# Tail of the output stage: the last pair of batches is added and stored one batch at a time, from two DMA queues

A Trainium2 kernel in raw Bass, reviewed for correctness before it was run.

## The reference

~~~python
import numpy as np
import jax
import jax.numpy as jnp
def _softmax(x, axis=-1):
    return jax.nn.softmax(x, axis=axis)
def _gelu(x):
    return jax.nn.gelu(x, approximate=True)
def _silu(x):
    return jax.nn.silu(x)
def _sigmoid(x):
    return jax.nn.sigmoid(x)
def _layernorm(x, axis=-1, eps=1e-05):
    m = jnp.mean(x, axis=axis, keepdims=True)
    v = jnp.var(x, axis=axis, keepdims=True)
    return (x - m) / jnp.sqrt(v + eps)
def _scatter_add(tgt, idx, src, axis=0):
    return tgt.at[idx].add(src)
def _segment_sum(src, seg, n):
    return jax.ops.segment_sum(src, seg, n)
kernel_name = 'mk_flamingo_gated_d1_seqx_r4_4a05f3'
def setup_inputs(seed: int=0):
    np.random.seed(seed)
    _w = jnp.asarray
    def _rec_inputs():
        import jax
        import jax.numpy as jnp
        _rk = jax.random.key(seed)
        x = -0.0002928 + 1 * jax.random.normal(jax.random.fold_in(_rk, 1), (16, 100, 256), jnp.float32)
        _lenS = 100 - jax.random.randint(jax.random.fold_in(_rk, 7), (16,), 0, max(1, 100 // 4) + 1, jnp.int32)
        _lenS2 = 361 - jax.random.randint(jax.random.fold_in(_rk, 8), (16,), 0, max(1, 361 // 4) + 1, jnp.int32)
        _ctx_1024P = jax.random.normal(jax.random.fold_in(_rk, 11), (16, 16, 256), jnp.float32)
        _ctx_1024c = jax.random.dirichlet(jax.random.fold_in(_rk, 511), 0.3 * jnp.ones((16,), jnp.float32), (16, 361))
        _ctx_1024t = jnp.einsum('bsk,bkd->bsd', _ctx_1024c, _ctx_1024P)
        _ctx_1024t = _ctx_1024t * jax.lax.rsqrt(jnp.mean(jnp.square(_ctx_1024t)) + 1e-12) * 0.953939
        ctx_1024 = -1.39393e-06 + 0.999914 * (_ctx_1024t + 0.3 * jax.random.normal(jax.random.fold_in(_rk, 611), (16, 361, 256), jnp.float32))
        _g = jax.random.normal(jax.random.fold_in(_rk, 9001), (2, 1), jnp.float32)
        _g = jnp.sign(_g) * jnp.maximum(jnp.abs(_g), 1.0) + (_g == 0) * 1.0
        g_xattn = _g[0]
        g_ffn = _g[1]
        return (x, ctx_1024, g_xattn, g_ffn)
    x, ctx_1024, g_xattn, g_ffn = _rec_inputs()
    def _L0_xattn_setup():
        import jax, jax.numpy as jnp
        import numpy as np
        D_MODEL = 256
        N_HEADS = 16
        D_HEAD = D_MODEL // N_HEADS
        key = jax.random.key(seed)
        ks = jax.random.split(key, 11)
        B, T = (2, 512)
        s = 1.0 / np.sqrt(D_MODEL)
        return {'query': jax.random.normal(ks[0], (B, T, D_MODEL), dtype=jnp.float32), 'key': jax.random.normal(ks[1], (B, T, D_MODEL), dtype=jnp.float32), 'value': jax.random.normal(ks[2], (B, T, D_MODEL), dtype=jnp.float32), 'Wq': jax.random.normal(ks[3], (D_MODEL, D_MODEL), dtype=jnp.float32) * s, 'bq': jnp.zeros((D_MODEL,), dtype=jnp.float32), 'Wk': jax.random.normal(ks[4], (D_MODEL, D_MODEL), dtype=jnp.float32) * s, 'bk': jnp.zeros((D_MODEL,), dtype=jnp.float32), 'Wv': jax.random.normal(ks[5], (D_MODEL, D_MODEL), dtype=jnp.float32) * s, 'bv': jnp.zeros((D_MODEL,), dtype=jnp.float32), 'Wh': jax.random.normal(ks[6], (D_MODEL, D_MODEL), dtype=jnp.float32) * s, 'bh': jnp.zeros((D_MODEL,), dtype=jnp.float32)}
    _L0_xattn_all = _L0_xattn_setup()
    _L0_xattn_in = {k: v for k, v in _L0_xattn_all.items() if k in ('Wq', 'bq', 'Wk', 'bk', 'Wv', 'bv', 'Wh', 'bh')}
    del _L0_xattn_all
    def _L0_ffn_setup():
        import jax, jax.numpy as jnp
        import numpy as np
        B, S, D, F, E, R, K = (1, 128, 256, 1024, 8, 16, 2)
        SCALING = 32.0 / 16.0
        EPS = 1e-06
        def _forward(x, norm_w, w1, w3, w2, gate_w, a1, b1, a3, b3, a2, b2):
            Bq, Sq, Dq = x.shape
            nx = x * jax.lax.rsqrt(jnp.mean(x * x, axis=-1, keepdims=True) + EPS) * norm_w
            t = nx.reshape(-1, Dq)
            probs = jax.nn.softmax(t @ gate_w.T, axis=-1)
            topw, topi = jax.lax.top_k(probs, K)
            topw = topw / jnp.sum(topw, axis=-1, keepdims=True)
            weights = jnp.sum(jax.nn.one_hot(topi, E, dtype=t.dtype) * topw[..., None], axis=1)
            base1 = t @ w1.T
            base3 = t @ w3.T
            h1 = base1[None] + SCALING * jnp.einsum('etr,efr->etf', jnp.einsum('td,erd->etr', t, a1), b1)
            h3 = base3[None] + SCALING * jnp.einsum('etr,efr->etf', jnp.einsum('td,erd->etr', t, a3), b3)
            act = jax.nn.silu(h1) * h3
            out_e = jnp.einsum('etf,df->etd', act, w2) + SCALING * jnp.einsum('etr,edr->etd', jnp.einsum('etf,erf->etr', act, a2), b2)
            out = jnp.einsum('te,etd->td', weights, out_e)
            return out.reshape(Bq, Sq, Dq)
        key = jax.random.key(seed)
        ks = jax.random.split(key, 12)
        w = lambda k, shape: jax.random.normal(k, shape, dtype=jnp.float32) * 0.02
        return {'x': jax.random.normal(ks[0], (B, S, D), dtype=jnp.float32), 'norm_w': jnp.ones((D,), jnp.float32), 'w1': w(ks[1], (F, D)), 'w3': w(ks[2], (F, D)), 'w2': w(ks[3], (D, F)), 'gate_w': w(ks[4], (E, D)), 'a1': w(ks[5], (E, R, D)), 'b1': w(ks[6], (E, F, R)), 'a3': w(ks[7], (E, R, D)), 'b3': w(ks[8], (E, F, R)), 'a2': w(ks[9], (E, R, F)), 'b2': w(ks[10], (E, D, R))}
    _L0_ffn_all = _L0_ffn_setup()
    _L0_ffn_in = {k: v for k, v in _L0_ffn_all.items() if k in ('norm_w', 'w1', 'w3', 'w2', 'gate_w', 'a1', 'b1', 'a3', 'b3', 'a2', 'b2')}
    del _L0_ffn_all
    return {'x': x, 'ctx_1024': ctx_1024, 'g_xattn': g_xattn, 'g_ffn': g_ffn, 'L0_xattn_Wq': _L0_xattn_in['Wq'], 'L0_xattn_bq': _L0_xattn_in['bq'], 'L0_xattn_Wk': _L0_xattn_in['Wk'], 'L0_xattn_bk': _L0_xattn_in['bk'], 'L0_xattn_Wv': _L0_xattn_in['Wv'], 'L0_xattn_bv': _L0_xattn_in['bv'], 'L0_xattn_Wh': _L0_xattn_in['Wh'], 'L0_xattn_bh': _L0_xattn_in['bh'], 'L0_ffn_norm_w': _L0_ffn_in['norm_w'], 'L0_ffn_w1': _L0_ffn_in['w1'], 'L0_ffn_w3': _L0_ffn_in['w3'], 'L0_ffn_w2': _L0_ffn_in['w2'], 'L0_ffn_gate_w': _L0_ffn_in['gate_w'], 'L0_ffn_a1': _L0_ffn_in['a1'], 'L0_ffn_b1': _L0_ffn_in['b1'], 'L0_ffn_a3': _L0_ffn_in['a3'], 'L0_ffn_b3': _L0_ffn_in['b3'], 'L0_ffn_a2': _L0_ffn_in['a2'], 'L0_ffn_b2': _L0_ffn_in['b2']}
def reference(x, ctx_1024, g_xattn, g_ffn, L0_xattn_Wq, L0_xattn_bq, L0_xattn_Wk, L0_xattn_bk, L0_xattn_Wv, L0_xattn_bv, L0_xattn_Wh, L0_xattn_bh, L0_ffn_norm_w, L0_ffn_w1, L0_ffn_w3, L0_ffn_w2, L0_ffn_gate_w, L0_ffn_a1, L0_ffn_b1, L0_ffn_a3, L0_ffn_b3, L0_ffn_a2, L0_ffn_b2):
    import jax
    import jax.numpy as jnp
    def _L0_xattn_ref(query, key, value, Wq, bq, Wk, bk, Wv, bv, Wh, bh):
        import jax, jax.numpy as jnp
        import numpy as np
        D_MODEL = 256
        N_HEADS = 16
        D_HEAD = D_MODEL // N_HEADS
        B, T_src, _ = query.shape
        T_dst = key.shape[1]
        Q = query @ Wq.T + bq
        K = key @ Wk.T + bk
        V = value @ Wv.T + bv
        Q = Q.reshape(B, T_src, N_HEADS, D_HEAD).transpose(0, 2, 1, 3)
        K = K.reshape(B, T_dst, N_HEADS, D_HEAD).transpose(0, 2, 1, 3)
        V = V.reshape(B, T_dst, N_HEADS, D_HEAD).transpose(0, 2, 1, 3)
        dot = jnp.einsum('bhsd,bhtd->bhst', Q, K) / np.sqrt(D_HEAD)
        scores = jax.nn.softmax(dot, axis=-1)
        out = jnp.einsum('bhst,bhtd->bhsd', scores, V)
        out = out.reshape(B, T_src, D_MODEL)
        return out @ Wh.T + bh
    def _L0_ffn_ref(x, norm_w, w1, w3, w2, gate_w, a1, b1, a3, b3, a2, b2):
        import jax, jax.numpy as jnp
        import numpy as np
        B, S, D, F, E, R, K = (1, 128, 256, 1024, 8, 16, 2)
        SCALING = 32.0 / 16.0
        EPS = 1e-06
        def _forward(x, norm_w, w1, w3, w2, gate_w, a1, b1, a3, b3, a2, b2):
            Bq, Sq, Dq = x.shape
            nx = x * jax.lax.rsqrt(jnp.mean(x * x, axis=-1, keepdims=True) + EPS) * norm_w
            t = nx.reshape(-1, Dq)
            probs = jax.nn.softmax(t @ gate_w.T, axis=-1)
            topw, topi = jax.lax.top_k(probs, K)
            topw = topw / jnp.sum(topw, axis=-1, keepdims=True)
            weights = jnp.sum(jax.nn.one_hot(topi, E, dtype=t.dtype) * topw[..., None], axis=1)
            base1 = t @ w1.T
            base3 = t @ w3.T
            h1 = base1[None] + SCALING * jnp.einsum('etr,efr->etf', jnp.einsum('td,erd->etr', t, a1), b1)
            h3 = base3[None] + SCALING * jnp.einsum('etr,efr->etf', jnp.einsum('td,erd->etr', t, a3), b3)
            act = jax.nn.silu(h1) * h3
            out_e = jnp.einsum('etf,df->etd', act, w2) + SCALING * jnp.einsum('etr,edr->etd', jnp.einsum('etf,erf->etr', act, a2), b2)
            out = jnp.einsum('te,etd->td', weights, out_e)
            return out.reshape(Bq, Sq, Dq)
        return _forward(x, norm_w, w1, w3, w2, gate_w, a1, b1, a3, b3, a2, b2)
    x = x + jnp.tanh(g_xattn[0]) * _L0_xattn_ref(_layernorm(x, axis=-1), ctx_1024, ctx_1024, L0_xattn_Wq, L0_xattn_bq, L0_xattn_Wk, L0_xattn_bk, L0_xattn_Wv, L0_xattn_bv, L0_xattn_Wh, L0_xattn_bh)
    x = x + jnp.tanh(g_ffn[0]) * _L0_ffn_ref(_layernorm(x, axis=-1), L0_ffn_norm_w, L0_ffn_w1, L0_ffn_w3, L0_ffn_w2, L0_ffn_gate_w, L0_ffn_a1, L0_ffn_b1, L0_ffn_a3, L0_ffn_b3, L0_ffn_a2, L0_ffn_b2)
    return x
_drawn_inputs = setup_inputs
def setup_inputs(seed=0):
    import zlib
    import numpy as np
    out = dict(_drawn_inputs(seed))
    spreads = {'L0_xattn_bq': (0.0, 0.494),
     'L0_xattn_bk': (0.0, 0.8),
     'L0_xattn_bv': (0.0, 0.1),
     'L0_xattn_bh': (0.0, 0.1),
     'L0_ffn_norm_w': (1.0, 0.6)}
    factors = {'L0_ffn_gate_w': 8.0,
     'L0_ffn_a1': 8.0,
     'L0_ffn_b1': 8.0,
     'L0_ffn_a3': 8.0,
     'L0_ffn_b3': 8.0,
     'L0_ffn_a2': 8.0,
     'L0_ffn_b2': 8.0}
    for name, (base, spread) in spreads.items():
        noise = np.random.default_rng([zlib.crc32(name.encode()), seed]).standard_normal(out[name].shape)
        drawn = base * np.exp(spread * noise) if base else spread * noise
        out[name] = jnp.asarray(drawn.astype(out[name].dtype))
    for name, factor in factors.items():
        out[name] = (out[name] * factor).astype(out[name].dtype)
    return out
~~~

## The kernel before

This version passed the check below.

Parts that the change does not touch are left out, as marked.

~~~python
from contextlib import ExitStack
import concourse.bass as bass
from concourse import mybir
ALU = mybir.AluOpType
ACT = mybir.ActivationFunctionType
F32 = mybir.dt.float32
F32R = mybir.dt.float32r
U32 = mybir.dt.uint32
I32 = mybir.dt.int32
AX = mybir.AxisListType
B, S, D = 16, 100, 256
T, TP = 361, 362
H, DH = 16, 16
KT = D // 128
NQ = 4
T0 = [0, 121, 241]
TW = [121, 120, 120]
NT = len(T0)
UN = NQ * NT
VW = DH + 1
CS = 4 * S
NC = B // 4
E_, R, F = 8, 16, 1024
FT = F // 128
ER = E_ * R
LN_EPS, RMS_EPS = 1e-5, 1e-6
def spread(ap, axis, n):
    return ap.broadcast_to([n if i == axis else w for i, w in enumerate(ap.shape)])
def program(nc, x, ctxT, g_x, g_f, wqT, bq, wkT, bk, wvT, bv, whT, bh,
            norm_w, w1T, w3T, w2T, agT, b1T, b3T, a2T, b2T, out):
    es = ExitStack()
    with es:
        sb = lambda n, s, d=F32: es.enter_context(nc.sbuf_tensor(n, s, d))
        sem = lambda n: es.enter_context(nc.semaphore(n))
        o_dram = nc.dram_tensor("o_dram", [B, H * S, DH], F32, kind="Internal").ap()
        v_dram = nc.dram_tensor("v_dram", [H * S, DH], F32, kind="Internal").ap()
        q_dram = nc.dram_tensor("q_dram", [2, 128, NC, 4 * KT * S], F32, kind="Internal").ap()
# ... lines 38 to 66 left out
        with ExitStack() as early:
            sb0 = lambda n, s, d=F32: early.enter_context(nc.sbuf_tensor(n, s, d))
# ... lines 69 to 74 left out
        with ExitStack() as whole:
            w1, w3, b1s, b3s, a2 = [whole.enter_context(nc.sbuf_tensor(n, sh, F32)) for n, sh in shapes[0:5]]
            whole.enter_context(nc.sbuf_tensor("ag_gap", shapes[5][1], F32))
            ag, w2 = [whole.enter_context(nc.sbuf_tensor(n, sh, F32)) for n, sh in shapes[5:7]]
# ... lines 79 to 83 left out
        sba = lambda n, s, d=F32: mid.enter_context(nc.sbuf_tensor(n, s, d))
# ... lines 85 to 88 left out
        KS, QS = [None] * 3, [None] * 3
# ... lines 90 to 131 left out
        with ExitStack() as half:
            zt = half.enter_context(nc.sbuf_tensor("zt", [ER, 2, CS], F32))
# ... lines 134 to 139 left out
        ps = [es.enter_context(nc.psum_tensor(f"bank{i}", [128, 512], F32)) for i in range(8)]
# ... lines 141 to 149 left out
        LAST = NC * FT - 1
        TERMS = ((0, 0), (1, 0), (0, 1))
# ... lines 152 to 159 left out
        names = ("wq_in wk_in wv_in w_in sm_in cr_a cr_b exp_ok xo xi zero craw_ok ident_ok st0 st1 st2 st3 rstd_ok nmr_ok xb_ok xn_ok xn1_ok xnT_t xnT_ok ones va_ok "
                 "q_mm q_h q_l tg_ok bh_ok tbh_ok wkv_h wkv_l ctx_ha ctx_h ctx_l pe_k act_kh dve_kl pe_v act_v "
                 "pe_cT act_c pe_s dve_s pe_st act_e pe_pv act_o pe_oT dve_rz dve_on pe_onT dve_ot pe_y dve_x1 done "
                 "fw_in fw2_in iota_ok erow_s erow_ok tgf_ok g0 g1 nw a_w p_w a_tx pe_t1 a_tth d_ttl pe_g d_lg d_max d_idx d_dm d_ix d_w silu_ok a_th "
                 "nm_ok pe_u a_uh d_ul pe_ix d_mk p_md pe_w d_wb d_u0 p_u1 pe_h1 pe_h3 a_sil d_hb d_aw a_awh p_awl d_aws a_sh p_sl d_al "
                 "pe_z d_zt d_zm pe_fy pe_b2 a_fo d_fo pe_out f_out").split()
        m = {n: sem("s_" + n) for n in names}
        QD = 6 * 16
# ... lines 168 to 173 left out
        qst = [sem(f"s_qst{i}") for i in range(3)]
        x_in = [sem(f"s_x_in{i}") for i in range(NC)]
        ctx_in = [sem(f"s_ctx_in{i}") for i in range(2)]
        q_out = [sem(f"s_q_out{i}") for i in range(2)]
# ... lines 178 to 181 left out
        def wait(eng, name, value):
            s = m[name] if isinstance(name, str) else name
            if isinstance(value, int) and value <= 0:
                return
            eng.wait_ge(s, value)
        STEPS = range(-2, B + 2)
# ... lines 188 to 194 left out
        def _(sp):
            def x_load(c):
                sp.dma_start(xs[:, 4 * c:4 * c + 4, :], x[4 * c:4 * c + 4].rearrange("b s d -> s b d")).then_inc(x_in[c], 16)
            sp.dma_start(xs[:, 0:2, :], x[0:2].rearrange("b s d -> s b d")).then_inc(x_in[0], 16)
            sp.dma_start(wq[:], wqT).then_inc(m["wq_in"], 16)
            sp.dma_start(bqs[:], bq).then_inc(m["wq_in"], 16)
# ... lines 201 to 224 left out
                            sp.dma_start(QS[0][row + DH * odd:row + DH * odd + DH, :, odd, :, :].rearrange("p g j s -> p g (j s)").bitcast(F32),
                                         src[odd][:, :, 0, 0:KT * S]).then_inc(qs0, 16)
                    for g in range(1, 4):
                        k_stack(0, g)
                    sp.wait_ge(m["q_l"], 2 * KT)
                    for hl in range(2):
                        sp.dma_start(q_dram[hl, :, 0, KT * S:], qn[:, 0, hl, 1:].rearrange("p b j s -> p (b j s)").bitcast(F32)).then_inc(q_out[0], 16)
                if i == -1:
                    sp.wait_ge(m["q_l"], 3 * KT)
                    for hl in range(2):
                        sp.dma_start(q_dram[hl, :, 1, :], qn[:, 1, hl].rearrange("p b j s -> p (b j s)").bitcast(F32)).then_inc(q_out[1], 16)
                    sp.wait_ge(m["act_kh"], KT * 2)
                    for g in range(2):
                        k_stack(1, g)
                    for g in range(2, 4):
                        k_stack(1, g)
                    sp.dma_start(v_dram.rearrange("(h s) d -> h s d", h=H), spread(bv.rearrange("(h o d) -> h o d", h=H, o=1), 1, S)).then_inc(m["w_in"], 16)
                    sp.dma_start(wh[:], whT).then_inc(m["w_in"], 16)
                if has_k(i) and i >= 0:
                    wait(sp, "pe_st", i * UN)
                    sp.wait_ge(m["pe_s"], i * H + H)
                    sp.wait_ge(m["act_kh"], KT * (i + 3))
                    k_stack(i + 2, 0)
                if has_k(i) and i >= 0:
                    for g in range(1, 4):
                        k_stack(i + 2, g)
                if has_o(i):
                    wait(sp, "dve_on", i)
                    sp.dma_start(o_dram[i - 1].rearrange("(h s) d -> s h d", h=H), on[:]).then_inc(m["xo"], 16)
                if i == 0:
                    sp.wait_ge(m["w_in"], 2 * 16)
                    sp.dma_start(xr[:], v_dram.rearrange("(r c) d -> r (c d)", c=H)).then_inc(m["xi"], 16)
                if has_o(i):
                    wait(sp, "xo", 16 * i)
                    wait(sp, "pe_onT", i)
                    sp.dma_start(xr[:], o_dram[i - 1].rearrange("(r c) d -> r (c d)", c=H)).then_inc(m["xi"], 16)
            second_halves = ((w1[:, :, hi_half], w1T[:, :, hi_half]), (w3[:, :, hi_half], w3T[:, :, hi_half]), (b1s[:, hi_half], b1T[:, hi_half]),
                             (b3s[:, hi_half], b3T[:, hi_half]), (a2[:, hi_f], a2T[:, hi_f]), (w2[:, hi_f], w2T[:, hi_f]))
            for i in STEPS:
                body(i)
                if i == B - 1:
                    for dst, src in second_halves:
                        sp.dma_start(dst, src).then_inc(m["fw2_in"], 16)
            for b in range(0, B, 2):
                sp.wait_ge(m["f_out"], b // 2 + 1)
                sp.dma_start(out[b:b + 2].rearrange("b s d -> s b d"), xs[:, b:b + 2, :]).then_inc(m["done"], 16)
            sp.wait_ge(m["done"], 16 * (B // 2))
        @block.gpsimd
        def _(pool):
            nc.gpsimd.memset(ident[:], 0.0).then_inc(m["ident_ok"], 1)
            pool.wait_ge(m["ident_ok"], 1)
            nc.gpsimd.affine_select(out=ident[:], in_=ident[:], compare_op=ALU.not_equal, fill=1.0, base=0,
                                    pattern=[[-1, 128]], channel_multiplier=1).then_inc(m["ident_ok"], 1)
            nc.gpsimd.iota(erow_i[:], pattern=[[0, 1]], base=0, channel_multiplier=1).then_inc(m["iota_ok"], 1)
            for n in range(3):
                nc.gpsimd.memset(QS[n][:].bitcast(F32), 0.0).then_inc(m["zero"], 1)
            def low_w(w):
                pool.wait_ge(m["wkv_h"], w + 1)
                nc.gpsimd.tensor_tensor(wkv[:, w, 1], wst[:, w], wkv[:, w, 0].bitcast(F32), ALU.subtract).then_inc(m["wkv_l"], 1)
            def ctx_low(b):
                if b == 1:
                    pool.wait_ge(m["ctx_ha"], 1)
                else:
                    pool.wait_ge(m["ctx_h"], b if b else 1)
                nc.gpsimd.tensor_tensor(cth[:, b % 2, 1], craw[:, b % 2], cth[:, b % 2, 0].bitcast(F32), ALU.subtract).then_inc(m["ctx_l"], 1)
            def q_load(b, row, hl):
                src = q_dram[hl].rearrange("(g o p) c s -> o p g c s", g=4, o=2)[:, :, :, b // 4, b % 4 * KT * S:(b % 4 + 1) * KT * S]
                for odd in range(2):
                    pool.dma_start(QS[b % 3][row + DH * odd:row + DH * odd + DH, :, odd, :, :].rearrange("p g j s -> p g (j s)").bitcast(F32),
                                   src[odd]).then_inc(qst[b % 3], 16)
            def ctx_load(b):
                wait(pool, "ctx_l", b - 1)
                pool.dma_start(craw[:, b % 2, :, 0:T], ctxT[b]).then_inc(ctx_sw[b % 2], 16)
            def k_stack_low(b, g0=0, g1=4):
                pool.wait_ge(m["dve_kl"], KT * b + KT)
                for g in range(g0, g1):
                    pool.dma_start(KS[b % 3][64:96, g, :, :].rearrange("p j t -> p (j t)").bitcast(F32),
                                   kn[32 * g:32 * g + 32, b % 2, 1, :, :].rearrange("p j t -> p (j t)").bitcast(F32)).then_inc(klst[b % 3][g], 16)
            late = ((w1[:, :, lo_half], w1T[:, :, lo_half]), (w3[:, :, lo_half], w3T[:, :, lo_half]), (w2[:, lo_f], w2T[:, lo_f]),
                    (b1s[:, lo_half], b1T[:, lo_half]), (b3s[:, lo_half], b3T[:, lo_half]), (a2[:, lo_f], a2T[:, lo_f]), (ag[:], agT), (b2s[:], b2T))
            def late_load(n):
                if n == 0:
                    pool.wait_ge(q_out[0], 64)
                    pool.wait_ge(q_out[1], 64)
                dst, src = late[n]
                pool.dma_start(dst, src).then_inc(m["fw_in"], 16)
            ctx_low(0)
            low_w(0)
            low_w(1)
            k_stack_low(0, 0, 2)
            pool.wait_ge(m["zero"], 3)
            pool.wait_ge(q_first, 32)
# ... lines 317 to 323 left out
            def body(i):
# ... lines 325 to 334 left out
                if 2 <= i <= B - 3:
                    pool.wait_ge(m["xn_ok"], B - 2)
                    pool.wait_ge(m["tbh_ok"], 1)
                    for b in range(i - 2, B if i == B - 3 else i - 1):
                        nc.gpsimd.tensor_tensor(xs[:, b, :], xs[:, b, :], tbh[:], ALU.add).then_inc(m["xb_ok"], 1)
                if i >= 0 and has_k(i):
                    wait(pool, "pe_st", i * UN)
# ... lines 342 to 359 left out
            def second_u(n, low):
                pool.wait_ge(m["p_md"], n + 1)
                if low:
                    pool.wait_ge(m["d_ul"], 2 * n + 2)
                else:
                    pool.wait_ge(m["a_uh"], 2 * n + 2)
                nc.gpsimd.tensor_tensor((uth, utl)[low][n % 2][:, 2:4], (uTh, uTl)[low][:].bitcast(F32),
                                        spread(md[:].rearrange("p (o s) -> p o s", o=1), 1, 2), ALU.mult).then_inc(m["p_u1"], 1)
            def slot_low(g, slot):
                pool.wait_ge(m["a_awh"], 2 * g + slot + 1)
# ... lines 370 to 397 left out
        def _(act):
            act.dma_start(xs[:, 2:4, :], x[2:4].rearrange("b s d -> s b d")).then_inc(x_half, 16)
            act.dma_start(wst[:, 0], wkT).then_inc(m["wk_in"], 16)
            act.dma_start(craw[:, 0, :, 0:T], ctxT[0]).then_inc(ctx_in[0], 16)
# ... lines 402 to 473 left out
            for b in range(2, 4):
                nc.scalar.activation(xn[:, b, :], xs[:, b, :], ACT.Identity, bias=nmr[:, b:b + 1], scale=rstd[:, b:b + 1]).then_inc(m["xn1_ok"], 1)
            turned(0)
            turned(1)
# ... lines 478 to 522 left out
            def normed_x(n, k):
                b = 4 * n + k
                act.wait_ge(m["nw"], 13 if n < 2 else 26)
                wait(act, "pe_t1", 2 * n)
                nc.scalar.activation(tx[:, k], xs[:, b, :], ACT.Identity, bias=nms[:, b:b + 1], scale=scl[:, b:b + 1]).then_inc(m["a_tx"], 1)
            def tokens_high(n, j):
                act.wait_ge(m["pe_t1"], 2 * n + j + 1)
# ... lines 530 to 556 left out
            def body(i):
# ... lines 558 to 586 left out
                if i == 0:
                    q_store(2)
                    act.wait_ge(m["sm_in"], 4 * 16)
                    nc.scalar.activation(tgx[:], gx[:], ACT.Tanh).then_inc(m["tg_ok"], 1)
                    nc.scalar.activation(tgf[:], gf[:], ACT.Tanh).then_inc(m["tgf_ok"], 1)
                if i == 1:
                    q_store(3)
# ... lines 594 to 637 left out
                expo(B - 1, 5)
                expo(B - 1, 6)
                expo(B - 1, 7)
                expo(B - 1, 8)
                expo(B - 1, 9)
                halves_of_weight(0)
                expo(B - 1, 10)
                expo(B - 1, 11)
                nc.scalar.activation(warm_s[:], nmr[:, 0:1], ACT.Silu).then_inc(m["silu_ok"], 1)
            for i in range(0, B - 2):
                body(i)
            late_step()
            last_step()
            act.wait_ge(m["pe_pv"], B * UN)
            act.wait_ge(m["pe_oT"], B - 1)
            nc.scalar.activation(osb[:].rearrange("p q s -> p (q s)"), pO[:, 0:CS], ACT.Copy).then_inc(m["act_o"], 1)
            for g in range(NC * FT):
                c, f = g // FT, g % FT
                more = c + 1 < NC
                silu(g, 0)
                if c == 0 and 1 <= f < 4:
                    w_high(5 + 2 * f)
                    w_high(6 + 2 * f)
                if more and f < 2:
                    normed_x(c + 1, 2 * f)
                    normed_x(c + 1, 2 * f + 1)
                if more and f == 4:
                    halves_of_weight(c + 1)
                if c and f == 1:
                    out_half(c - 1)
                if g:
                    slot_high(g, 0)
                silu(g, 1)
                if g == 0:
                    slot_high(g, 0)
                slot_high(g, 1)
                if g < LAST:
                    sum_high(g)
                if more and f == 2:
                    tokens_high(c + 1, 0)
                    tokens_high(c + 1, 1)
                if more and f == 4:
                    u_high(c + 1, 0)
                    u_high(c + 1, 1)
            out_half(NC - 1)
        @block.vector
        def _(dve):
            nc.vector.memset(nmax[:], 0.0).then_inc(m["nm_ok"], 1)
            nc.vector.memset(va[:, :, :, :, DH:VW], 1.0).then_inc(m["va_ok"], 1)
            nc.vector.memset(craw[:, :, :, T:TP], 0.0).then_inc(m["craw_ok"], 1)
            nc.vector.memset(KS[0][96:97].bitcast(F32), 1.0).then_inc(m["ones"], 1)
            def ctx_high(b):
                if b == 0:
                    dve.wait_ge(ctx_in[0], 16)
                else:
                    dve.wait_ge(ctx_sw[b % 2], 16 * (b // 2))
                    dve.wait_ge(m["pe_v"], NT * (b - 1))
                nc.vector.tensor_copy(cth[:, b % 2, 0], craw[:, b % 2]).then_inc(m["ctx_h"], 1)
            def stat(c):
                dve.wait_ge(x_in[c], 16)
                for b in range(4 * c, 4 * c + 4):
                    if b == 2:
                        dve.wait_ge(x_half, 16)
                    nc.vector.bn_stats(stats[:, b, :], xs[:, b, :]).then_inc(m["st0"], 1)
            def spread_of(n, b0, b1):
                dve.wait_ge(m["st0"], b1)
                for b in range(b0, b1):
                    nc.vector.bn_aggr(mv[:, b, :], stats[:, b, :]).then_inc(m["st1"], 1)
                dve.wait_ge(m["st1"], b1)
                nc.vector.tensor_scalar(rv[:, b0:b1], mv[:, b0:b1, 1], LN_EPS, None, ALU.add).then_inc(m["st2"], 1)
                dve.wait_ge(m["st2"], n + 1)
                nc.vector.reciprocal(rv[:, b0:b1], rv[:, b0:b1]).then_inc(m["st3"], 1)
            def shift_of(n, b0, b1):
                dve.wait_ge(m["rstd_ok"], n + 1)
                nc.vector.scalar_tensor_tensor(nmr[:, b0:b1], mv[:, b0:b1, 0], -1.0, rstd[:, b0:b1], ALU.mult, ALU.mult).then_inc(m["nmr_ok"], 1)
                dve.wait_ge(m["nmr_ok"], n + 1)
            def normed(b0, b1):
                for b in range(b0, b1):
                    nc.vector.tensor_scalar(xn[:, b % 8, :], xs[:, b, :], rstd[:, b:b + 1], nmr[:, b:b + 1],
                                            ALU.mult, ALU.add).then_inc(m["xn_ok"], 1)
            def q_low(c, j, r=slice(0, 4)):
                dve.wait_ge(m["q_h"], c * KT + j + 1)
                nc.vector.scalar_tensor_tensor(qn[:, c % 2, 1, r, j, :], pT[j][:, r.start * S:r.stop * S].rearrange("p (b s) -> p b s", b=r.stop - r.start),
                                               bqs[:, j:j + 1], qn[:, c % 2, 0, r, j, :].bitcast(F32),
                                               ALU.add, ALU.subtract).then_inc(m["q_l"], 1)
            def k_low(b, j):
                dve.wait_ge(m["act_kh"], KT * b + j + 1)
                if j == 0 and b > 1:
                    for g in range(4):
                        wait(dve, klst[(b - 2) % 3][g], stacked(16, b - 2, (b - 2) % 3))
                nc.vector.scalar_tensor_tensor(kn[:, b % 2, 1, j, :], pP[(1, 0)[j]][:, 0:TP], bks[:, j:j + 1],
                                               kn[:, b % 2, 0, j, :].bitcast(F32), ALU.add, ALU.subtract).then_inc(m["dve_kl"], 1)
            def variance(b):
                dve.wait_ge(m["dve_x1"], b + 1)
                nc.vector.bn_stats(stats[:, b, :], xs[:, b, :]).then_inc(m["g0"], 1)
                dve.wait_ge(m["g0"], b + 1)
                nc.vector.bn_aggr(mv[:, b, :], stats[:, b, :]).then_inc(m["g1"], 1)
            def root(group, k):
                r = slice(group * (B // 2), (group + 1) * (B // 2))
                if k:
                    wait(dve, "nw", 13 * group + k)
                else:
                    wait(dve, "g1", (group + 1) * (B // 2))
                if k == 0:
                    last = nc.vector.tensor_scalar(tmpv[:, r], mv[:, r, 1], 1.0 + RMS_EPS, RMS_EPS * LN_EPS, ALU.mult, ALU.add)
                elif k == 1:
                    last = nc.vector.tensor_scalar(gi[:, r], tmpv[:, r].bitcast(I32), 1, None, ALU.logical_shift_right)
                elif k == 2:
                    last = nc.vector.tensor_scalar(scl[:, r].bitcast(I32), gi[:, r], -1.0, float(0x5F3759DF), ALU.mult, ALU.add)
                elif k == 12:
                    last = nc.vector.scalar_tensor_tensor(nms[:, r], mv[:, r, 0], -1.0, scl[:, r], ALU.mult, ALU.mult)
                elif k % 3 == 0:
                    last = nc.vector.tensor_tensor(rt[:, r], tmpv[:, r], scl[:, r], ALU.mult)
                elif k % 3 == 1:
                    last = nc.vector.scalar_tensor_tensor(rt[:, r], rt[:, r], -0.5, scl[:, r], ALU.mult, ALU.mult)
                else:
                    last = nc.vector.scalar_tensor_tensor(scl[:, r], rt[:, r], 1.5, scl[:, r], ALU.add, ALU.mult)
                last.then_inc(m["nw"], 1)
            def tokens_low(n, j):
                dve.wait_ge(m["a_tth"], 2 * n + j + 1)
                bank = pX[n][j]
                nc.vector.scalar_tensor_tensor(ttl[n % 2][:, j], bank[:, 0:CS], nw[:, j:j + 1], tth[n % 2][:, j].bitcast(F32),
                                               ALU.mult, ALU.subtract).then_inc(m["d_ttl"], 1)
            def logits(n):
                dve.wait_ge(m["pe_g"], n + 1)
                nc.vector.tensor_reduce(lg[:], bG[n][0:S, 0:8 * E_].rearrange("p (b h e) -> p b e h", b=4, h=2), AX.X, ALU.add).then_inc(m["d_lg"], 1)
            def best_two(n):
                dve.wait_ge(m["d_lg"], n + 1)
# ... lines 766 to 779 left out
            def weights_of_two(n):
                dve.wait_ge(m["pe_w"], n + 1)
                for slot, half in ((0, 0.5), (1, -0.5)):
                    nc.vector.tensor_scalar(wbT[n % 2][:, slot], bW[n][:, 0:CS], half, 0.5, ALU.mult, ALU.add).then_inc(m["d_wb"], 1)
            def u_low(n, a):
                dve.wait_ge(m["a_uh"], 2 * n + a + 1)
                nc.vector.tensor_tensor(uTl[:, a], bU[n][a][:, 0:CS], uTh[:, a].bitcast(F32), ALU.subtract).then_inc(m["d_ul"], 1)
            def masks(n):
                dve.wait_ge(m["pe_ix"], n + 1)
                for slot in range(2):
                    nc.vector.tensor_scalar(mk[n % 2][:, slot], bI[n][slot][:, 0:CS], erow[:, 0:1], 2.0,
                                            ALU.is_equal, ALU.mult).then_inc(m["d_mk"], 1)
            def first_u(n, low):
                dve.wait_ge(m["d_mk"], 2 * n + 2)
                dve.wait_ge(m["d_ul"], 2 * n + 2)
                nc.vector.tensor_tensor((uth, utl)[low][n % 2][:, 0:2], (uTh, uTl)[low][:].bitcast(F32),
                                        spread(mk[n % 2][:, 0:1], 1, 2), ALU.mult).then_inc(m["d_u0"], 1)
            def second(n):
                dve.wait_ge(m["d_mk"], 2 * n + 2)
                nc.vector.tensor_tensor(md[:], mk[n % 2][:, 1], mk[n % 2][:, 0], ALU.subtract).then_inc(m["p_md"], 1)
            def second_u(n, low):
                dve.wait_ge(m["p_md"], n + 1)
                dve.wait_ge(m["d_ul"], 2 * n + 2)
                nc.vector.tensor_tensor((uth, utl)[low][n % 2][:, 2:4], (uTh, uTl)[low][:].bitcast(F32),
                                        spread(md[:].rearrange("p (o s) -> p o s", o=1), 1, 2), ALU.mult).then_inc(m["p_u1"], 1)
            def gated(g, slot):
                n = 2 * g + slot
# ... lines 807 to 809 left out
                wait(dve, "p_awl", n - 1)
                nc.vector.tensor_tensor(hb[:, slot], sil[:, slot], pU[1][:, 0:CS], ALU.mult).then_inc(m["d_hb"], 1)
            def weighted(g, slot):
                n = 2 * g + slot
                dve.wait_ge(m["d_hb"], n + 1)
                if g % FT == 0 and slot == 0:
                    dve.wait_ge(m["d_wb"], 2 * (g // FT) + 2)
                nc.vector.tensor_tensor(hb[:, slot], hb[:, slot], wbT[g // FT % 2][:, slot], ALU.mult).then_inc(m["d_aw"], 1)
            def summed(g):
                dve.wait_ge(m["d_aw"], 2 * g + 2)
                wait(dve, "a_sh", g)
                wait(dve, "p_sl", g)
                nc.vector.tensor_tensor(aws[:], hb[:, 0], hb[:, 1], ALU.add).then_inc(m["d_aws"], 1)
            def slot_low_last():
                dve.wait_ge(m["a_awh"], 2 * LAST + 2)
                dve.wait_ge(m["pe_z"], LAST - 1)
                nc.vector.tensor_tensor(awl[:, LAST % 2, 1], hb[:, 1], awh[:, LAST % 2, 1].bitcast(F32), ALU.subtract).then_inc(m["d_al"], 1)
            def low_rank_last(slot):
                dve.wait_ge(m["pe_z"], LAST + slot + 1)
                dve.wait_ge(m["pe_out"], 2 * (NC - 1))
                nc.vector.tensor_tensor(zt[:, slot], pZ[slot][:, 0:CS], mk[(NC - 1) % 2][:, slot], ALU.mult).then_inc(m["d_zt"], 1)
            def low_rank(c):
                dve.wait_ge(m["pe_z"], FT * (c + 1))
                wait(dve, "pe_out", 2 * c)
                for slot in range(2):
                    nc.vector.tensor_tensor(zt[:, slot], pZ[slot][:, 0:CS], mk[c % 2][:, slot], ALU.mult).then_inc(m["d_zt"], 1)
                dve.wait_ge(m["d_zt"], 2 * c + 2)
                wait(dve, "pe_b2", 2 * c)
                nc.vector.tensor_tensor(zm[:], zt[:, 0], zt[:, 1], ALU.add).then_inc(m["d_zm"], 1)
            def out_half(c):
                dve.wait_ge(m["pe_b2"], 2 * c + 2)
                nc.vector.tensor_copy(fo[:, 1], pY[1][:, 0:CS]).then_inc(m["d_fo"], 1)
            def added(c, pair):
                dve.wait_ge(m["pe_out"], 2 * c + pair + 1)
                xb = xs[:, 4 * c + 2 * pair:4 * c + 2 * pair + 2, :].rearrange("p b d -> p (b d)")
                nc.vector.scalar_tensor_tensor(xb, ps[6 + pair][0:S, 0:2 * D], tgf[0:S, :], xb, ALU.mult, ALU.add).then_inc(m["f_out"], 1)
            def shares(i):
                dve.wait_ge(m["pe_oT"], i)
                o3 = pP[1][0:S, :].rearrange("p (h c) -> p h c", c=32)
                nc.vector.reciprocal(rz[:].rearrange("p (h o) -> p h o", o=1), o3[:, :, DH:VW]).then_inc(m["dve_rz"], 1)
            def quotient(i):
# ... lines 851 to 853 left out
                nc.vector.tensor_tensor(on[:], o3[:, :, 0:DH], spread(rz[:].rearrange("p (h o) -> p h o", o=1), 2, DH),
                                        ALU.mult).then_inc(m["dve_on"], 1)
            def turned_o(i):
                dve.wait_ge(m["pe_onT"], i)
                nc.vector.tensor_copy(ot[:].rearrange("p k s -> p (k s)"), pP[1][:, 0:KT * S]).then_inc(m["dve_ot"], 1)
            def first_sum(i):
                dve.wait_ge(m["pe_y"], i)
                wait(dve, "xb_ok", i - 1)
                nc.vector.scalar_tensor_tensor(xs[:, i - 2, :], pP[1][0:S, 0:D], tgx[0:S, :], xs[:, i - 2, :],
                                               ALU.mult, ALU.add).then_inc(m["dve_x1"], 1)
            def head(b, h):
                n = b * H + h
# ... lines 866 to 922 left out
            def body(i):
# ... lines 924 to 954 left out
                if i == 1:
                    dve.wait_ge(m["pe_y"], 1)
                    dve.wait_ge(m["tg_ok"], 1)
                    nc.vector.tensor_tensor(bhs[:], pP[1][0:S, 0:D], bhs[:], ALU.add).then_inc(m["bh_ok"], 1)
                    dve.wait_ge(m["bh_ok"], 1)
                    nc.vector.tensor_scalar(tbh[:], bhs[:], tgx[0:S, :], None, ALU.mult).then_inc(m["tbh_ok"], 1)
                elif has_y(i) and i < B - 3:
                    first_sum(i)
# ... lines 963 to 1018 left out
            dve.wait_ge(m["tgf_ok"], 1)
            for g in range(NC * FT):
                c, f = g // FT, g % FT
                more = c + 1 < NC
                gated(g, 0)
                if g == 0:
# ... lines 1025 to 1036 left out
                    out_half(c - 1)
                if c == 0 and f >= 5:
                    for k in range(5 * (f - 5), min(5 * (f - 4), 13)):
                        root(1, k)
                gated(g, 1)
                if g < 2:
                    turned_o(B + g)
                weighted(g, 1)
                if g < LAST:
                    summed(g)
                if c and f == 0:
                    low_rank(c - 1)
                if c and f == 1:
                    added(c - 1, 0)
                    added(c - 1, 1)
                if c == 0 and 1 <= f < 4:
                    w_low(5 + 2 * f)
                if g == 4:
                    variance(15)
                if more and f == 2:
                    tokens_low(c + 1, 0)
                    tokens_low(c + 1, 1)
                if more and f == 3:
                    logits(c + 1)
                    best_two(c + 1)
                if more and f == 4:
                    u_low(c + 1, 0)
                    u_low(c + 1, 1)
                if more and f == 5:
                    masks(c + 1)
                    first_u(c + 1, 0)
                if more and f == 6:
                    first_u(c + 1, 1)
                    weights_of_two(c + 1)
            low_rank_last(0)
            slot_low_last()
            low_rank_last(1)
            dve.wait_ge(m["d_zt"], 2 * NC)
            dve.wait_ge(m["pe_b2"], 2 * (NC - 1))
            nc.vector.tensor_tensor(zm[:], zt[:, 0], zt[:, 1], ALU.add).then_inc(m["d_zm"], 1)
            dve.wait_ge(m["pe_b2"], 2 * NC)
            for pair in range(2):
                cs = slice(pair * 2 * S, (pair + 1) * 2 * S)
                nc.vector.tensor_copy(fo[:, 1, cs], pY[1][:, cs]).then_inc(m["d_fo"], 1)
            added(NC - 1, 0)
            added(NC - 1, 1)
        @block.tensor
        def _(pe):
            mm = nc.tensor.matmul
            pe.wait_ge(m["ident_ok"], 2)
            def turn(n):
                if n == 1:
                    pe.wait_ge(m["xn1_ok"], 2)
                else:
                    pe.wait_ge(m["xn_ok"], 2 * n + 2 if n == 0 else 2 * n)
                if n == 2:
                    pe.wait_ge(m["act_v"], 3)
                wait(pe, "xnT_ok", n - 1)
                for k in range(2):
                    for j in range(KT):
                        last = nc.tensor.transpose((pT[2], pO)[n % 2][:, (k * KT + j) * S:(k * KT + j + 1) * S],
                                                   xn[:, (2 * n + k) % 8, j * 128:(j + 1) * 128], ident[0:S, 0:S])
                last.then_inc(m["xnT_t"], 1)
            def q_proj(c, j):
                if j == 0:
                    pe.wait_ge(m["wq_in"], 32)
                    pe.wait_ge(m["xnT_ok"], 2 * c + 2)
                if c:
                    pe.wait_ge(m["q_l"], c * KT + j + 1)
                for k in range(KT):
                    last = mm(pT[j][:, 0:CS], wq[:, k, j * 128:(j + 1) * 128], xnT[:, k, c * CS:(c + 1) * CS],
                              start=k == 0, stop=k == KT - 1)
                last.then_inc(m["q_mm"], 1)
            def k_proj(b, j):
                if j == 0:
                    pe.wait_ge(m["wkv_l"], 1)
                    pe.wait_ge(m["ctx_l"], b + 1)
                k_part(b, j, 0, 6)
            def k_part(b, j, p0, p1):
                for p in range(p0, p1):
                    (hw, hc), k = TERMS[p // KT], p % KT
                    last = mm(pP[(1, 0)[j]][:, 0:TP], wkv[:, 0, hw, k, j * 128:(j + 1) * 128],
                              cth[:, b % 2, hc, k, :], start=p == 0, stop=p == 5)
                if p1 == 6:
                    last.then_inc(m["pe_k"], 1)
            def v_proj(b, t):
                v_part(b, t, 0, 6)
            def v_part(b, t, p0, p1):
                bank = (pS[0], pS[1], pT[2])[t] if b == 0 else pP[1] if b == 1 and t == 1 else pP[0]
                for p in range(p0, p1):
                    (hw, hc), k = TERMS[p // KT], p % KT
# ... lines 1128 to 1131 left out
            def s_head(b, h):
                n = b * H + h
                g, j = h // 4, h % 4 // 2
                if h == 0:
                    if b == 0:
                        pe.wait_ge(qs0, 64)
                    wait(pe, qst[b % 3], stacked(QD, b, b % 3) - (64 if b % 3 == 0 else 0))
                if h % 4 == 0:
                    wait(pe, kst[b % 3][g], stacked(32, b, b % 3))
# ... lines 1141 to 1155 left out
            def st_unit(b, u):
# ... lines 1157 to 1163 left out
                if b == 0 and u < KT:
                    pe.wait_ge(m["q_l"], KT * NC + KT - 1 + u)
                for j in range(KT):
                    last = mm(pT[u % 3][0:TW[t], j * 2 * S:(j + 1) * 2 * S],
# ... lines 1168 to 1181 left out
            def o_turn(i):
                if has_k(i):
                    wait(pe, "dve_kl", KT * (i + 2) + 1)
                else:
                    wait(pe, "act_c", min(2 * i + 1, 2 * B))
                    wait(pe, "dve_x1", i - 2)
# ... lines 1188 to 1211 left out
            def token_turn(n, j):
# ... lines 1213 to 1220 left out
                else:
                    pe.wait_ge(m["f_out"], 2 * (n - 1))
                pe.wait_ge(m["a_tx"], 4 * n + 4)
                for k in range(4):
# ... lines 1225 to 1354 left out
            def out_turn_last():
                pe.wait_ge(m["d_wb"], 2 * NC)
                pe.wait_ge(m["a_fo"], NC)
                for k in range(4):
                    nc.tensor.transpose(ps[6 + k // 2][0:S, k % 2 * D:k % 2 * D + 128], fo[:, 0, k * S:(k + 1) * S], ident[:])
                for k in range(4):
                    if k % 2 == 0:
                        pe.wait_ge(m["d_fo"], NC + k // 2)
                    col = k % 2 * D + 128
                    last = nc.tensor.transpose(ps[6 + k // 2][0:S, col:col + 128], fo[:, 1, k * S:(k + 1) * S], ident[:])
                    if k % 2:
                        last.then_inc(m["pe_out"], 1)
            def down_low(c):
                pe.wait_ge(m["d_zm"], c + 1)
                for half in range(2):
                    mm(pY[half][:, 0:CS], b2s[:, half * 128:(half + 1) * 128], zm[:], start=False, stop=True).then_inc(m["pe_b2"], 1)
            def out_turn(c):
                pe.wait_ge(m["a_fo"], c + 1)
                pe.wait_ge(m["d_fo"], c + 1)
                pe.wait_ge(m["d_wb"], 2 * min(c + 2, NC))
                for k in range(4):
                    for half in range(2):
                        col = k % 2 * D + half * 128
                        last = nc.tensor.transpose(ps[6 + k // 2][0:S, col:col + 128], fo[:, half, k * S:(k + 1) * S], ident[:])
                    if k % 2:
                        last.then_inc(m["pe_out"], 1)
            def keep_warm(n):
                pe.wait_ge(m["q_l"], 3 * KT)
# ... lines 1383 to 1442 left out
            pe.wait_ge(ones_in, 32)
            pe.wait_ge(m["xnT_ok"], 2 * NC)
            def body(i):
                b = i + 2
# ... lines 1447 to 1625 left out
INPUTS = ("x ctxT g_x g_f wqT bq wkT bk wvT bv whT bh norm_w w1T w3T w2T agT b1T b3T a2T b2T").split()
def kernel(**inputs):
# ... lines 1628 to 1652 left out
    for n in INPUTS:
        arrays[n] = laid[n]
        args.append(nc.dram_tensor(n, laid[n].shape, mybir.dt.from_np(laid[n].dtype), kind="ExternalInput").ap())
    args.append(nc.dram_tensor("y", (B, S, D), F32, kind="ExternalOutput").ap())
# ... lines 1657 to 1660 left out
~~~

## The change

The change shortens the end of the kernel. The last gated residual add, over batches 14 and 15, becomes two adds of 256 columns. The SP queue can then store batch 14 while VectorE still works on batch 15, and the ACT queue, idle by then, stores batch 15. The counts of `f_out` and `done` each grow by one to match.

~~~diff
--- before.py
+++ after.py
@@ -266,10 +266,11 @@
                     for dst, src in second_halves:
                         sp.dma_start(dst, src).then_inc(m["fw2_in"], 16)
             for b in range(0, B, 2):
                 sp.wait_ge(m["f_out"], b // 2 + 1)
-                sp.dma_start(out[b:b + 2].rearrange("b s d -> s b d"), xs[:, b:b + 2, :]).then_inc(m["done"], 16)
-            sp.wait_ge(m["done"], 16 * (B // 2))
+                n = 1 if b == B - 2 else 2
+                sp.dma_start(out[b:b + n].rearrange("b s d -> s b d"), xs[:, b:b + n, :]).then_inc(m["done"], 16)
+            sp.wait_ge(m["done"], 16 * (B // 2 + 1))
         @block.gpsimd
         def _(pool):
             nc.gpsimd.memset(ident[:], 0.0).then_inc(m["ident_ok"], 1)
             pool.wait_ge(m["ident_ok"], 1)
@@ -679,8 +680,10 @@
                 if more and f == 4:
                     u_high(c + 1, 0)
                     u_high(c + 1, 1)
             out_half(NC - 1)
+            act.wait_ge(m["f_out"], 2 * NC + 1)
+            act.dma_start(out[B - 1:B].rearrange("b s d -> s b d"), xs[:, B - 1:B, :]).then_inc(m["done"], 16)
         @block.vector
         def _(dve):
             nc.vector.memset(nmax[:], 0.0).then_inc(m["nm_ok"], 1)
             nc.vector.memset(va[:, :, :, :, DH:VW], 1.0).then_inc(m["va_ok"], 1)
@@ -1078,9 +1081,12 @@
             for pair in range(2):
                 cs = slice(pair * 2 * S, (pair + 1) * 2 * S)
                 nc.vector.tensor_copy(fo[:, 1, cs], pY[1][:, cs]).then_inc(m["d_fo"], 1)
             added(NC - 1, 0)
-            added(NC - 1, 1)
+            dve.wait_ge(m["pe_out"], 2 * NC)
+            for o in range(2):
+                xb = xs[:, B - 2 + o, :]
+                nc.vector.scalar_tensor_tensor(xb, ps[7][0:S, o * D:(o + 1) * D], tgf[0:S, :], xb, ALU.mult, ALU.add).then_inc(m["f_out"], 1)
         @block.tensor
         def _(pe):
             mm = nc.tensor.matmul
             pe.wait_ge(m["ident_ok"], 2)
~~~

## The check

The check is the build for the chip, then a run in the instruction-level simulator with its race detector on. The run must end, and the outputs must be finite and agree with the reference within bounds. The ways it can end:

A. it passes
B. a data race: two accesses to the same memory (SBUF, PSUM or DRAM) that nothing orders, a PSUM bank conflict among them
C. a semaphore race: a wait that different increments can meet, or an increment or clear that is not ordered with a wait and can change what the wait sees
D. deadlock or hang: instructions wait on each other for ever, whether the build finds the cycle, the simulator stops, or the run times out
E. NaN or inf turns up in an output or on the way
F. wrong values: finite, but they differ from the reference by more than the check allows
G. a read of memory that was never written or still holds another tile's data, or an access out of bounds
H. the build refuses the kernel: no space, an operand or instruction that the hardware rules do not allow, or a check of the builder such as low-precision accumulation
I. the chip stops the program with an error

## The review, before the run

**`f_out` counts.** `added` increments once per call. The calls for `c` = 0..2 give 6, and `added(NC - 1, 0)` gives 7. The new loop gives 8 after batch 14 and 9 after batch 15. SP waits for `b // 2 + 1`, so at `b = 14` it waits for 8 and sends batch 14 only (`n = 1`). ACT waits for `2 * NC + 1` = 9 and sends batch 15. All increments come from VectorE in program order, so no other increment can meet either wait early. The other visible wait, `pe.wait_ge(m["f_out"], 2 * (n - 1))`, needs at most 4 and keeps its meaning.

**`done` counts.** SP issues eight DMAs: seven of two batches and one of one batch. ACT issues one. That is 9 × 16 = 144, and SP waits for `16 * (B // 2 + 1)` = 144. The Trainium skill's DMA page warns that DMAs in flight on one semaphore can fill each other's partial counts. Here the only wait shown is for the full total, which cannot be reached until all nine have landed. Mixing queues on one semaphore appears to exist already. The pool waits for 64 on `q_out[0]`, while the SP lines shown for it give 32, and ACT's `q_store` calls plausibly give the rest.

**Deadlock.** ACT's wait stands after `out_half(NC - 1)`, its last contribution to `a_fo`. PE's `out_turn_last` needs `a_fo` at NC and `d_fo` up to NC + 1. VectorE issues both final `fo` copies before the adds. Nothing after ACT's wait feeds PE or VectorE, so no cycle closes. SP's final wait depends on ACT's DMA, which depends only on `f_out` at 9.

**PSUM.** `added(NC - 1, 1)` waited for `pe_out` at 2·3 + 1 + 1 = 8 and read `ps[7][0:S, 0:512]`. The new code waits for `2 * NC` = 8 and reads columns 0:256 and 256:512 of the same bank. `out_turn_last` increments `pe_out` on the last transpose of `k = 3`, after all four writes into `ps[7]`. Column `k % 2 * D` puts `k = 2` at 0 and `k = 3` at 256, which match batches 14 and 15.

**SBUF `xs`.** The first add writes `xs[:, 14, :]` and the second `xs[:, 15, :]`. SP may read batch 14 during the second add, but the bytes are disjoint. ACT reads batch 15 only after the ninth increment. The second add does not read the first one's result, so no wait between them is needed. The older writes to these rows are ordered as they were before the split.

**DRAM.** SP's last store covers `out[14:15]` and ACT's covers `out[15:16]`. They neither overlap nor leave a gap.

**Shapes and legality.** `xb` is [100, 256], as in `first_sum`. The PSUM slice is [100, 256] and `tgf[0:S, :]` is the same scalar as before. There is one PSUM tensor input, and everything starts at partition 0. Both DMA sides are [100, 1, 256] in one dtype, and ACT already issues loads with `act.dma_start`.

**Names.** The new lines assign `n` in the SP function only after every `body(i)` call. No visible SP helper takes a free `n` from outside. `out` is not rebound in the visible ACT code.

**Numerics.** The same multiply and add run per element, only split by columns.

**Least trusted place.** `done` is now incremented by two queues with nothing ordering their DMAs. The wait for the exact total closes this.

A 95%, B 1%, C 2%, D 1%, E 0%, F 0.5%, G 0%, H 0.5%, I 0%.

Forecast: A

## The result

The version passed the check.

## An earlier try

An earlier version of this change failed with a data race:

~~~text
PsumBankConflict: PSUM bank conflict (core 0): Activation READ(bank1) and the earlier DVE READ(bank1) both use PSUM bank 1, partitions 0-31, and nothing orders them: the earlier instruction is DVE instruction #753 and engine Activation is only synchronized with DVE instructions through #752. Two engines may not access one 2048-byte PSUM bank within the same 32-partition quadrant at the same time, reads included and whether or not their bytes overlap (here partitions 0-127 on DVE and 0-127 on Activation): the bank is one single-ported RAM per partition and the hardware does not arbitrate. On trn2 the NEFF runs to completion and NRT reports TRAINIUM_NC_ERROR_TYPE_PSUM_COLLISION (NRT_EXEC_COMPLETED_WITH_ERR, code 1004), a colliding read can return corrupted data and a colliding Activation or DVE write is mostly dropped; measured for every pairing of a PE write, an Activation read or write and a DVE read or write in one block, clean across quadrants and across banks. Order the two with a semaphore wait, or put them on different banks. (neuron-cc's scheduler fences such pairs, in a pass concourse does not run; Tile serializes the accesses to each PSUM bank.)
[cut]
~~~

From that version to this one:

~~~diff
--- before.py
+++ after.py
@@ -675,20 +675,18 @@
                 if g < LAST:
                     sum_high(g)
                 if more and f == 2:
                     tokens_high(c + 1, 0)
                     tokens_high(c + 1, 1)
                 if more and f == 4:
                     u_high(c + 1, 0)
                     u_high(c + 1, 1)
             out_half(NC - 1)
-            act.wait_ge(m["pe_b2"], 2 * NC)
-            nc.scalar.activation(fo[:, 1, 2 * S:CS], pY[1][:, 2 * S:CS], ACT.Copy).then_inc(m["a_fo"], 1)
             act.wait_ge(m["f_out"], 2 * NC + 1)
             act.dma_start(out[B - 1:B].rearrange("b s d -> s b d"), xs[:, B - 1:B, :]).then_inc(m["done"], 16)
         @block.vector
         def _(dve):
             nc.vector.memset(nmax[:], 0.0).then_inc(m["nm_ok"], 1)
             nc.vector.memset(va[:, :, :, :, DH:VW], 1.0).then_inc(m["va_ok"], 1)
             nc.vector.memset(craw[:, :, :, T:TP], 0.0).then_inc(m["craw_ok"], 1)
             nc.vector.memset(KS[0][96:97].bitcast(F32), 1.0).then_inc(m["ones"], 1)
             def ctx_high(b):
@@ -1074,22 +1072,24 @@
                     first_u(c + 1, 1)
                     weights_of_two(c + 1)
             low_rank_last(0)
             slot_low_last()
             low_rank_last(1)
             dve.wait_ge(m["d_zt"], 2 * NC)
             dve.wait_ge(m["pe_b2"], 2 * (NC - 1))
             nc.vector.tensor_tensor(zm[:], zt[:, 0], zt[:, 1], ALU.add).then_inc(m["d_zm"], 1)
             dve.wait_ge(m["pe_b2"], 2 * NC)
-            nc.vector.tensor_copy(fo[:, 1, 0:2 * S], pY[1][:, 0:2 * S]).then_inc(m["d_fo"], 1)
+            for pair in range(2):
+                cs = slice(pair * 2 * S, (pair + 1) * 2 * S)
+                nc.vector.tensor_copy(fo[:, 1, cs], pY[1][:, cs]).then_inc(m["d_fo"], 1)
             added(NC - 1, 0)
+            dve.wait_ge(m["pe_out"], 2 * NC)
             for o in range(2):
-                dve.wait_ge(m["pe_out"], 2 * NC + o)
                 xb = xs[:, B - 2 + o, :]
                 nc.vector.scalar_tensor_tensor(xb, ps[7][0:S, o * D:(o + 1) * D], tgf[0:S, :], xb, ALU.mult, ALU.add).then_inc(m["f_out"], 1)
         @block.tensor
         def _(pe):
             mm = nc.tensor.matmul
             pe.wait_ge(m["ident_ok"], 2)
             def turn(n):
                 if n == 1:
                     pe.wait_ge(m["xn1_ok"], 2)
@@ -1358,25 +1358,23 @@
                     ds = slice(half * 128, (half + 1) * 128)
                     for t, (hw, hc) in enumerate(TERMS):
                         mm(pY[half][:, 0:CS], (w2h, w2l)[hw][:, FT - 1, ds], (awh, awl)[hc][:, LAST % 2, slot], start=False, stop=False)
             def out_turn_last():
                 pe.wait_ge(m["d_wb"], 2 * NC)
                 pe.wait_ge(m["a_fo"], NC)
                 for k in range(4):
                     nc.tensor.transpose(ps[6 + k // 2][0:S, k % 2 * D:k % 2 * D + 128], fo[:, 0, k * S:(k + 1) * S], ident[:])
                 for k in range(4):
-                    if k == 0:
-                        pe.wait_ge(m["d_fo"], NC)
-                    if k == 2:
-                        pe.wait_ge(m["a_fo"], NC + 1)
+                    if k % 2 == 0:
+                        pe.wait_ge(m["d_fo"], NC + k // 2)
                     col = k % 2 * D + 128
                     last = nc.tensor.transpose(ps[6 + k // 2][0:S, col:col + 128], fo[:, 1, k * S:(k + 1) * S], ident[:])
-                    if k:
+                    if k % 2:
                         last.then_inc(m["pe_out"], 1)
             def down_low(c):
                 pe.wait_ge(m["d_zm"], c + 1)
                 for half in range(2):
                     mm(pY[half][:, 0:CS], b2s[:, half * 128:(half + 1) * 128], zm[:], start=False, stop=True).then_inc(m["pe_b2"], 1)
             def out_turn(c):
                 pe.wait_ge(m["a_fo"], c + 1)
                 pe.wait_ge(m["d_fo"], c + 1)
                 pe.wait_ge(m["d_wb"], 2 * min(c + 2, NC))
~~~

## Which parts matter

Each of these was run through the same check:

- the change without its part at lines 270 to 271 (from `sp.dma_start(out[b:b + 2].rearrange("b s d -> s b d"), xs[:, b:b + 2, `) of the kernel before: failed with a data race ("RaceCondition: Single-core race (core 0) / READ(xs) without proper synchronization with prior op WRITE(xs) which is DVE instruction #757, but this READ is only synchronized with DVE instructions through #756. The current op is SDMA packets on HWDGE queue of SP (qSPDynamicHW) engines 0,1,2,3,4,5,6,7,8,9 (#194 on engine 0). / Prior Instruction I-4509 : DVE TensorScalarPtr out=[dt.float32@xs_set+3840:[[4096, 100], [1, 256]]] in=[dt.float32@bank7_set+256:[[512, 100], [1, 256]], dt.float32@tgf_set:[[1, 100], [1, 1]], dt.float32@xs_set+3840:[[4096, 100], [1, 2")
- the change without its part at lines 683 to 683 (from `@block.vector`) of the kernel before: deadlocked ("DeadlockException: Deadlock detected! / simulate(): machine quiescent with 5 timeline(s) still parked — deadlock: /   core 0 I-9565: parked on SemWait { wait: SyncWait { sync_type: semaphore, id: 157, ant_name: Some("s_done"), wait_mode: sem_ge_imm, wait_value: Some(144), wait_reg: None }, receive_overhead_ns: 0 }")
- the change without its part at lines 1082 to 1082 (from `added(NC - 1, 1)`) of the kernel before: deadlocked ("DeadlockException: Deadlock detected! / simulate(): machine quiescent with 5 timeline(s) still parked — deadlock: /   core 0 I-2654: parked on SemWait { wait: SyncWait { sync_type: semaphore, id: 212, ant_name: Some("s_f_out"), wait_mode: sem_ge_imm, wait_value: Some(9), wait_reg: None }, receive_overhead_ns: 4 }")

## Why

The change rests on `f_out` as the order between the VectorE adds and the two final stores, and on `done` as an exact total.

**The `f_out` counts.** `added` increments once per call: six calls for `c` = 0..2, then `added(NC - 1, 0)`, make 7. The new loop makes 8 after batch 14 and 9 after batch 15. SP waits for `b // 2 + 1`, which is 8 at `b = 14`, and `n = 1 if b == B - 2 else 2` limits that store to batch 14. ACT waits for `2 * NC + 1` = 9 before it stores batch 15.

**The narrowed SP store.** The run without it, which also kept the old total on `done`, failed with a data race. SP read `xs` against a DVE write at `xs_set+3840`, with SP "only synchronized with DVE instructions through #756" and the write being #757. The offset 3840 is 15 × 256, so the write is the batch 15 add. Its input `bank7_set+256` is the second half of `ps[7]`. Of the last pair, a wait for 8 covers batch 14 alone.

**The split add.** In the run without it, VectorE's code ends with the single call `added(NC - 1, 1)`, which brings `f_out` to 8. ACT's code ends, after `out_half(NC - 1)`, with its wait for 9 and the store behind it. VectorE has no further increment to give, and the run stopped parked on `s_f_out` with wait value 9.

**The ACT store.** In the run without it, SP issues eight DMAs and then reaches `sp.wait_ge(m["done"], 16 * (B // 2 + 1))`. Eight give 128 and no later code adds to that. The run stopped parked on `s_done` at 144. With the store there are nine DMAs, 9 × 16 = 144. The wait equals the whole total, so partial counts from two queues cannot meet it early.

**PSUM bank 1.** The earlier try let ACT copy `pY[1][:, 2 * S:CS]` while VectorE copied `pY[1][:, 0:2 * S]`. Both waited only for `pe_b2` at `2 * NC`, so nothing ordered one read against the other. The columns were disjoint, but the conflict was reported on bank 1 with reads on both sides. In this version VectorE makes both copies.

**PSUM bank 7.** `out_turn_last` increments `pe_out` only at `k` = 1 and 3, to 7 and 8. `dve.wait_ge(m["pe_out"], 2 * NC)` therefore comes after the last transpose into `ps[7]`, and both adds read a bank that PE has finished with. The earlier try incremented at `k` = 1, 2 and 3, and let the first add go at 8. The `k = 3` transpose into `ps[7]` was then still free to run beside the add's read. By the code that is a second bank conflict; the message, as far as it is printed, names only bank 1, so no run printed here shows it.

**Overlap that is allowed.** SP may read batch 14 of `xs` while the second add writes batch 15. The bytes are disjoint and this is SBUF. The stores cover `out[14:15]` and `out[15:16]`.

**Not settled.** No run left out only the new `pe_out` wait, or only the new total on `done`; both are not run. `added(NC - 1, 0)` waits only for 7, so without the new wait nothing visible on VectorE covers the last two writes of `ps[7]`. A wait left at 128 could be met with one of nine stores still in flight.

## On a chip

The pass does not show that the tail is faster: by the Trainium skill's page on DMA bandwidth and descriptors, DMAs issued from SP and ACT run on the same 16 engines and interleave, so the second queue saves only issue time. The exact wait for 144 rests on the same page's rule that only a full increment means that all the data has landed; no run on a chip is shown.

## The review in hindsight

The forecast of a pass was right. The deciding step was counting `f_out` trip by trip: "The new loop gives 8 after batch 14 and 9 after batch 15", matched against SP's wait for 8 with `n = 1` and ACT's wait for 9. The runs with parts left out hit these numbers: a race on batch 15 when SP stores two batches at 8, and stalls at 9 and at 144.

The PSUM paragraph was also sound. It noted that `pe_out` reaches 8 only after "all four writes into `ps[7]`", which is what the earlier try's increments at every `k` from 1 would have lost.

The review did not list the readers of `pY[1]` at the tail by engine, and that was the bank on which the earlier try failed. This change leaves both copies on VectorE, as in the version before it that passed, so nothing was missed. Its remark that mixing queues on one semaphore "appears to exist already" was an inference from the `q_out` counts; the argument from the exact total did not need it.

## What to carry to other kernels

When one instruction is split so that a later stage can start sooner, recount the semaphore and match every waiter to the bytes it then touches: a wait that covers the first part must not feed a store of both. When stores are spread over two queues that share one semaphore, with nothing ordering their DMAs, wait for the full total of all of them. Work on the same 32-partition quadrant of a PSUM bank, shared out between two engines, needs an order even when both only read and their columns are disjoint; keeping both parts on one engine removed that conflict here.
